# A change to a kernel

A Trainium2 kernel in Tile. Each change is traced through the code before it is run; then its result is given, and at the end why.

## The kernel

This version passes the check below. Lines that stand in the diff are not repeated here, as marked.

~~~python
from collections import deque
from contextlib import ExitStack
import concourse.bass as bass
import concourse.tile as tile
from concourse import mybir
from concourse.masks import make_identity, make_upper_triangular
from concourse._compat import with_exitstack
F32 = mybir.dt.float32
BF16 = mybir.dt.bfloat16
I32 = mybir.dt.int32
AF = mybir.ActivationFunctionType
ALU = mybir.AluOpType
AX = mybir.AxisListType
PSUM = bass.MemoryType.PSUM
P = 128
TS = 16
SC = 4
NS = 2
NH = 4
@with_exitstack
def kernel_body(
    ctx: ExitStack,
    tc: tile.TileContext,
    x: bass.AP,
    h0: bass.AP,
    w_ih: bass.AP,
    w_hh: bass.AP,
    b_ih: bass.AP,
    b_hh: bass.AP,
    w_gate: bass.AP,
    w_gate_up: bass.AP,
    w_down: bass.AP,
    w_sh_gate_up: bass.AP,
    w_sh_down: bass.AP,
    out: bass.AP,
):
    nc = tc.nc
    B, T, D = x.shape
    G3 = w_ih.shape[1]
    E = w_gate.shape[1]
    IM = w_down.shape[1]
    ISH = w_sh_down.shape[0]
    NQ = D // P
    NB = T // TS
    NSH = ISH // IM
    NF = IM // P
    assert B * TS == P and D == 512 and G3 == 3 * D and IM == 256 and ISH % IM == 0
    NTOK = B * T
    NT = (2 * NTOK - E) // P + E
    NM = NTOK // P
    NW = NQ + NF
    assert NT <= P and E * NW == 2 * 2 * 3 * NQ
    const = ctx.enter_context(tc.tile_pool(name="const", bufs=1))
    wts = ctx.enter_context(tc.tile_pool(name="wts", bufs=1))
# ... lines 55 to 115 stand in the diff
    seeds_n = const.tile([P, SC, P], F32, name="seeds_n")
    seed_hn = const.tile([P, P], F32, name="seed_hn")
    states = [const.tile([P, NQ, 32], F32, name=f"hT_{i}") for i in range(NH)]
    for st in [*seeds, seeds_n, seed_hn, *states]:
        nc.vector.memset(st, 0.0)
    tri = const.tile([P, P], BF16, name="tri")
    make_upper_triangular(nc, tri, val=1.0, diag=False)
    ones = const.tile([P, P], BF16, name="ones")
    nc.gpsimd.memset(ones, 1.0)
    before = const.tile([P, E, E], F32, name="before")
    upto = const.tile([P, E, E], F32, name="upto")
    nc.gpsimd.memset(before, 0.0)
    nc.gpsimd.memset(upto, 0.0)
    for e in range(E):
        if e:
            nc.gpsimd.memset(before[:, e, 0:e], 1.0)
        nc.gpsimd.memset(upto[:, e, 0 : e + 1], 1.0)
    def counting(name, n, base, step, channel):
        i = const.tile([P, n], I32, name=f"{name}_i")
        nc.gpsimd.iota(i, [[step, n]], base=base, channel_multiplier=channel)
        f = const.tile([P, n], F32, name=name)
        nc.vector.tensor_copy(f, i)
        return f
    part = counting("part", 1, 0, 0, 1)
    first_place = counting("first_place", E, 0, NTOK, 0)
    full = counting("full", NM, 0, P, 0)
    behind = counting("behind", 1, P - 1, 0, -1)
    ahead = counting("ahead", 1, 1 - P, 0, 1)
    row_of = counting("row_of", 1, 0, 0, 1)
    seq_i = const.tile([P, 1], I32, name="seq_i")
    nc.gpsimd.iota(seq_i, [[0, 1]], base=0, channel_multiplier=1)
    nc.vector.tensor_scalar(seq_i, seq_i, TS.bit_length() - 1, None, ALU.arith_shift_right)
    nc.vector.tensor_scalar(seq_i, seq_i, T - TS, None, ALU.mult)
# ... lines 149 to 154 stand in the diff
            dram.tile([4, B, TS, P], F32, name=f"gid_n_{i}"),
            dram.tile([4, B, TS, 2 * P], F32, name=f"gid_rz_{i}"),
# ... lines 157 to 177 stand in the diff
    lanes = we[:, 1, 1, 0:P].bitcast(I32)
# ... lines 179 to 217 stand in the diff
        def part(cols, last):
            issue(cols)
            if last and end is not None:
                end()
        return (
            MM,
            lambda: part(slice(0, D), True),
            [(MM / 2, lambda i=i: part(HALVES[i], i == 1)) for i in range(2)],
        )
    def project(k, g):
        box = {}
        def issue(q, cols):
            if q == 0 and cols.start == 0:
# ... lines 231 to 265 stand in the diff
        nT_of[c] = two.tile([P, SC, NQ, 32], F32, tag="nT", name=f"nT_{c}", bufs=1)
        nc.vector.transpose(
            nT_of[c].rearrange("p t q b -> p (t q b)"), seeds_n.rearrange("p t a -> p (t a)")
        )
    nT_of = {}
    def open_gate(n, g):
        if n >= T:
            return
# ... lines 274 to 293 stand in the diff
                    )
        def turned(g):
            gT = state.tile([P, NQ, 32], F32, tag=f"{g}T", name=f"{g}T_{n}")
            nc.vector.transpose(gT.rearrange("p a b -> p (a b)"), banks[g][:, 0:P])
            return gT[:, :, 0:B]
        def made(name):
            return state.tile([P, NQ, B], F32, tag=name, name=f"{name}_{n}")
        gr = turned("r")
        r = made("r")
        nc.scalar.activation(r, gr, AF.Sigmoid)
        open_gate(n + 1, "r")
        gn = turned("n")
        nt = made("nt")
        nc.vector.tensor_tensor(nt, gn, r, ALU.mult)
        open_gate(n + 1, "n")
        nc.vector.tensor_tensor(nt, nT_of[c][:, ts, :, 0:B], nt, ALU.add)
        nn = made("nn")
        nc.scalar.activation(nn, nt, AF.Tanh)
        gz = turned("z")
        z = made("z")
        nc.scalar.activation(z, gz, AF.Sigmoid)
        open_gate(n + 1, "z")
        hn = made("hn")
# ... lines 317 to 336 stand in the diff
        of_j = lg.unsqueeze(1).broadcast_to([P, E, E])
        of_e = lg.unsqueeze(2).broadcast_to([P, E, E])
        gt = two.tile([P, E, E], F32, tag="gt", name=f"gt_{k}", bufs=1)
        eq = two.tile([P, E, E], F32, tag="eq", name=f"eq_{k}", bufs=1)
        nc.vector.tensor_tensor(gt, of_j, of_e, ALU.is_gt)
        nc.vector.tensor_tensor(eq, of_j, of_e, ALU.is_equal)
        nc.vector.tensor_tensor(eq, eq, before, ALU.mult)
        nc.vector.tensor_tensor(gt, gt, eq, ALU.add)
        rank = two.tile([P, E], F32, tag="rank", name=f"rank_{k}")
        nc.vector.tensor_reduce(rank, gt, AX.X, ALU.add)
        rank_of[k] = rank
    def weigh(k):
        lg, rank = lg_of.pop(k), rank_of.pop(k)
        ch = two.tile([P, 2, E], F32, tag="ch", name=f"ch_{k}")
        for i in range(2):
            nc.vector.tensor_scalar(ch[:, i, :], rank, float(i), None, ALU.is_equal)
        any_ = two.tile([P, E], BF16, tag="any", name=f"any_{k}")
        nc.vector.tensor_tensor(any_, ch[:, 0, :], ch[:, 1, :], ALU.add)
        any_of[k] = any_
        gap8 = two.tile([P, E], F32, tag="gap8", name=f"gap8_{k}")
        nc.vector.tensor_tensor(gap8, ch[:, 0, :], ch[:, 1, :], ALU.subtract)
        nc.vector.tensor_tensor(gap8, gap8, lg, ALU.mult)
        gap = two.tile([P, 1], F32, tag="gap", name=f"gap_{k}")
        nc.vector.tensor_reduce(gap, gap8, AX.X, ALU.add)
        w2 = two.tile([P, 2], F32, tag="w2", name=f"w2_{k}")
        nc.scalar.activation(w2[:, 0:1], gap, AF.Sigmoid)
        nc.scalar.activation(w2[:, 1:2], gap, AF.Sigmoid, scale=-1.0)
        chosen[k] = ch
        weight_of[k] = w2
    def weigh_all(k):
        ch, w2 = chosen.pop(k), weight_of.pop(k)
        comb = said_0[:, :, 1]
        nc.vector.tensor_scalar(comb, ch[:, 0, :], w2[:, 0:1], None, ALU.mult)
        nc.vector.scalar_tensor_tensor(comb, ch[:, 1, :], w2[:, 1:2], comb, ALU.mult, ALU.add)
        nc.vector.tensor_scalar(
            said_0[:, :, 0], row_of.broadcast_to([P, E]), 0.0, None, ALU.add
        )
# ... lines 374 to 382 stand in the diff
            last = two.tile([P, E], F32, tag="last", name="last", bufs=1)
            nc.vector.tensor_scalar(last, any_, ahead, behind, ALU.mult, ALU.add)
            pl = two.tile([P, E], I32, tag="pl_0", name="pl_0", bufs=1)
            nc.vector.tensor_tensor(pl, place, last, ALU.add)
            nc.vector.tensor_copy(count, any_)
        else:
            ch, w2 = chosen.pop(k), weight_of.pop(k)
            nc.vector.tensor_tensor(ch, ch, place.unsqueeze(1).broadcast_to([P, 2, E]), ALU.mult)
            plf = two.tile([P, 2], F32, tag="plf", name=f"plf_{k}")
            nc.vector.tensor_reduce(plf, ch, AX.X, ALU.add)
            pl = two.tile([P, 2], I32, tag="pl", name=f"pl_{k}")
            nc.vector.tensor_copy(pl, plf)
            nc.vector.tensor_scalar(
                said[k % 2][:, :, 0], row_of.broadcast_to([P, 2]), float(k * TS), None, ALU.add
            )
            nc.vector.tensor_copy(said[k % 2][:, :, 1], w2)
            nc.vector.tensor_tensor(count, count, any_, ALU.add)
        places_of[k] = pl
    def enter(k, i):
        pl = places_of[k]
        nc.gpsimd.indirect_dma_start(
            out=listed.rearrange("r p v -> (r p) v"),
            out_offset=bass.IndirectOffsetOnAxis(ap=pl[:, i : i + 1], axis=0),
            in_=(said[k % 2] if k else said_0)[:, i, :],
# ... lines 407 to 419 stand in the diff
    def lay_tiles(part_no):
        if part_no == 0:
            ps = ps_mm.tile([P, E], F32, tag="mm", name="cntp")
# ... lines 423 to 429 stand in the diff
                full.unsqueeze(1).broadcast_to([P, E, NM]),
                ALU.is_gt,
            )
            nt = small([E], "nte")
            nc.vector.tensor_reduce(nt, more, AX.X, ALU.add)
            ee = small([E, E], "ee")
            nc.vector.tensor_tensor(ee, upto, nt.unsqueeze(1).broadcast_to([P, E, E]), ALU.mult)
            cum = small([E], "cum")
            nc.vector.tensor_reduce(cum, ee, AX.X, ALU.add)
            past = small([E], "past")
            nc.vector.tensor_scalar(past, cum, part, None, ALU.is_le)
            ex = small([1], "ex")
            nc.vector.tensor_reduce(ex, past, AX.X, ALU.add)
            spread = small([NT], "spread", BF16)
            nc.vector.tensor_scalar(spread, ident[:, 0:NT], ex, None, ALU.mult)
            nc.vector.tensor_tensor(past, past, nt, ALU.mult)
            no = small([1], "no")
            nc.vector.tensor_reduce(no, past, AX.X, ALU.add)
            nc.vector.tensor_tensor(no, part, no, ALU.subtract)
# ... lines 449 to 455 stand in the diff
                in_=listed.rearrange("r p v -> r (p v)"),
                in_offset=bass.IndirectOffsetOnAxis(ap=at, axis=0),
            )
            laid.update(spread=spread, got=got)
        elif part_no == 1:
            ps = ps_mm.tile([P, NT], F32, tag="mm", name="exp")
            nc.tensor.matmul(ps, ones, laid["spread"], start=True, stop=True)
            steer = small([NT], "steer", I32)
            nc.vector.tensor_scalar(steer, ps, float(E - 1), None, ALU.min)
            laid["steer"] = steer
        else:
            ps = for_transposes([2, P], "listp")
            for v in range(2):
                nc.tensor.transpose(ps[:, v, :], laid["got"][:, :, v], ident)
            row = small([NT], "row", I32)
            nc.vector.tensor_copy(row, ps[:, 0, 0:NT])
            share = small([NT], "share")
            nc.vector.tensor_copy(share, ps[:, 1, 0:NT])
            laid.update(row=row, share=share)
    po_of = {}
    def gated(ps, act):
        nc.scalar.activation(act, ps[:, 0:IM], AF.Sigmoid)
# ... lines 478 to 489 stand in the diff
        def turn():
# ... lines 491 to 565 stand in the diff
        if i < NT:
            xr_of[i] = xpool.tile([P, D], F32, tag="x", name=f"xr_{i}")
            nc.gpsimd.indirect_dma_start(
                out=xr_of[i],
                out_offset=None,
                in_=rows.rearrange("b t d -> (b t) d"),
                in_offset=bass.IndirectOffsetOnAxis(ap=laid["row"][:, i : i + 1], axis=0),
            )
    def tile_unit(i):
        box = {}
        def before_():
            ps = for_transposes([NQ, P], f"xrTp_{i}")
            xr = xr_of.pop(i)
            for q in range(NQ):
                nc.tensor.transpose(ps[:, q, :], xr[:, q * P : (q + 1) * P], ident)
            xrT = two.tile([P, NQ, P], F32, tag="xrT", name=f"xrT_{i}")
            nc.scalar.copy(xrT, ps)
            box["xrT"] = xrT
            fetch_rows(i + 2)
        def weights(w):
            if "e" not in box:
                box["e"] = nc.values_load(
                    laid["steer"][0:1, i : i + 1],
                    engines=(mybir.EngineType.PE,),
                    min_val=0,
# ... lines 591 to 597 stand in the diff
            if f == NF - 1:
                y = two.tile([P, D], F32, tag="y", name=f"y_{i}")
                nc.vector.tensor_scalar(
                    y, box["y"], laid["share"][:, i : i + 1], None, ALU.mult
                )
                nc.gpsimd.indirect_dma_start(
                    out=out.rearrange("b t d -> (b t) d"),
                    out_offset=bass.IndirectOffsetOnAxis(
                        ap=laid["row"][:, i : i + 1], axis=0
                    ),
                    in_=y,
                    in_offset=None,
                    compute_op=ALU.add,
                )
        return unit(
            f"t{i}",
            box,
            lambda q: box["xrT"][:, q, :],
# ... lines 616 to 696 stand in the diff
            step(n)
            if (n + 1) % SC == 0 and n + 1 < T:
                turn_seeds((n + 1) // SC)
                if (n + 1) // SC + NS - 1 < T // SC:
                    load_seeds((n + 1) // SC + NS - 1)
            for _, work in at.get(t, ()):
                work()
            if loads and (k < 2 or k == NB - 1 or t % 2):
                loads.popleft()()
# ... lines 706 to 748 stand in the diff
    "L0_ffn_w_gate", "L0_ffn_w_gate_up", "L0_ffn_w_down", "L0_ffn_w_sh_gate_up", "L0_ffn_w_sh_down",
]
_OUTS = [((8, 256, 512), "float32")]
def kernel(**inputs):
    import numpy as _np
    import concourse.bacc as _bacc
    import concourse.tile as _tile
    from concourse import mybir as _mybir
    from concourse.bass_utils import run_bass_kernel_spmd as _run
    nc = _bacc.Bacc("TRN2", target_bir_lowering=False, num_devices=1)
    arrays, args = {}, []
    for name in _INS:
        a = _np.ascontiguousarray(inputs[name])
        arrays[f"in_{name}_dram"] = a
        args.append(nc.dram_tensor(f"in_{name}_dram", a.shape, _mybir.dt.from_np(a.dtype), kind="ExternalInput").ap())
    for i, (shape, dtype) in enumerate(_OUTS):
        dt = _mybir.dt.from_np(_np.dtype(dtype))
        args.append(nc.dram_tensor(f"out_{i}_dram", shape, dt, kind="ExternalOutput").ap())
    with _tile.TileContext(nc) as tc:
        kernel_body(tc, *args)
    r = _run(nc, [arrays], core_ids=[0])
    return r.results[0]["out_0_dram"]
~~~

## The check

Each version is built for the chip and then run in the instruction-level simulator with its race detector on. The run must end, and the outputs must be finite and agree with the reference within bounds. A version can fail by a data race, a semaphore race, a deadlock, NaN or inf, wrong values, a read of memory that it has not written, or a refusal by the build. The simulator fills memory that was never written with NaN and refuses most reads of bytes that still belong to an earlier tile. Tile gives a tile its slot at its first write; tiles of one tag take their slots in the order in which the code first writes them, while other ready work may be reordered; a deadlock over slots is found when the kernel is built. The race detector takes semaphore waits and drains, with what follows from them, as order. Queue order serves between TensorE's matmuls and transposes, except in the row-tile case below; on another engine it does not order a compute instruction's write after an earlier compute instruction's read, whatever the distance. It also counts as data races, when nothing orders them, two engines on one PSUM bank and 32-partition quadrant, reads included; two matmuls from different row tiles of one tiling mode into one bank and quadrant; and two Pool instructions in which different Q7 cores both read or both write the same 16 partitions, the cores being counted from each operand's start partition. A wait on an engine's compute instruction covers its earlier compute instructions. Most reads of SBUF or PSUM bytes last written under another tensor's name are refused, padding included.

## Change 1, to the kernel above

~~~diff
--- before.py
+++ after.py
@@ -55,61 +55,74 @@
     xpool = ctx.enter_context(tc.tile_pool(name="xpool", bufs=3))
     state = ctx.enter_context(tc.tile_pool(name="state", bufs=1))
     two = ctx.enter_context(tc.tile_pool(name="two", bufs=2))
-    three = ctx.enter_context(tc.tile_pool(name="three", bufs=2))
+    three = ctx.enter_context(tc.tile_pool(name="three", bufs=3))
     dram = ctx.enter_context(tc.tile_pool(name="dram", bufs=1, space=bass.MemoryType.DRAM))
     ps_gru = ctx.enter_context(tc.tile_pool(name="ps_gru", bufs=1, space=PSUM))
     ps_mm = ctx.enter_context(tc.tile_pool(name="ps_mm", bufs=3, space=PSUM))
-    ps_t = ctx.enter_context(tc.tile_pool(name="ps_t", bufs=1, space=PSUM))
-    ps_o = ctx.enter_context(tc.tile_pool(name="ps_o", bufs=1, space=PSUM))
+    ps_o = ctx.enter_context(tc.tile_pool(name="ps_o", bufs=2, space=PSUM))
     ctx.enter_context(tc.manual_schedule())
     x_tiles = {}
-    def load_x(k, queue=nc.sync):
-        xt = xpool.tile([P, D], F32, tag="x", name=f"x_{k}")
-        queue.dma_start(xt, x[:, k * TS : (k + 1) * TS, :])
+    NG = 4
+    def by_turns(t_, k):
+        v = t_.rearrange("(g c) t (j m) -> j c t g m", c=2, j=4)[:, :, k * TS : (k + 1) * TS]
+        return [(slice(32 * j + TS * c, 32 * j + TS * (c + 1)), v[j, c]) for j in range(4) for c in range(2)]
+    def load_x(k, queues=(nc.sync,)):
+        xt = xpool.tile([P, NG, P], F32, tag="x", name=f"x_{k}")
+        for i, (ps, src) in enumerate(by_turns(x, k)):
+            queues[i % len(queues)].dma_start(xt[ps], src)
         x_tiles[k] = xt
-    load_x(0)
+    def by_state(w):
+        v = w.rearrange("(j q i) n -> j i q n", j=4, i=32)
+        return [(slice(32 * j, 32 * j + 32), v[j]) for j in range(4)]
+    load_x(0, (nc.sync, nc.scalar))
     we = wts.tile([P, E, NW, D], F32, name="we")
     wih = we[:, E - 2 : E].rearrange("p e w n -> p (e w n)").rearrange("p (q n) -> p q n", q=NQ)
     whh = we[:, E - 4 : E - 2].rearrange("p e w n -> p (e w n)").rearrange("p (q n) -> p q n", q=NQ)
-    for g in range(3):
-        nc.sync.dma_start(
-            wih[:, :, g * D : (g + 1) * D],
-            w_ih[:, g * D : (g + 1) * D].rearrange("(q p) n -> p q n", p=P),
-        )
     bias = const.tile([P, G3], F32, name="bias")
     bias_row = we[0:1, 0, 0:3].rearrange("p w n -> p (w n)")
+    bias_h = we[0:1, 0, 3:5].rearrange("p w n -> p (w n)")
     nc.scalar.dma_start(bias_row, b_ih.unsqueeze(0))
-    bias_h = we[0:1, 0, 3:5].rearrange("p w n -> p (w n)")
     nc.scalar.dma_start(bias_h, b_hh[0 : 2 * D].unsqueeze(0))
+    for g in range(3):
+        cols = slice(g * D, (g + 1) * D)
+        for ps, src in by_state(w_ih[:, cols]):
+            nc.sync.dma_start(wih[ps, :, cols], src)
     h = state.tile([P, NQ, 32], F32, name="h")
     nc.vector.memset(h, 0.0)
-    h0v = h0.rearrange("b (q j i) -> b j q i", q=NQ, j=4)
+    h0v = h0.rearrange("b (j q i) -> b j q i", q=NQ, j=4)
     for j in range(4):
         nc.scalar.dma_start(h[32 * j : 32 * j + B], h0v[:, j])
     load_x(1)
-    for q in range(NQ):
-        nc.sync.dma_start(whh[:, q, :], w_hh[q * P : (q + 1) * P, :])
-    wg = wts.tile([P, NQ, E], F32, name="wg")
+    for g in (0, 2, 1):
+        cols = slice(g * D, (g + 1) * D)
+        for ps, src in by_state(w_hh[:, cols]):
+            nc.sync.dma_start(whh[ps, :, cols], src)
+    wg = wts.tile([P, NQ, 32], F32, name="wg")
+    nc.vector.memset(wg, 0.0)
     wsu = [wts.tile([P, NQ, 2, IM], F32, name=f"wsu_{c}") for c in range(NSH)]
     wsd = [wts.tile([P, NF, D], F32, name=f"wsd_{c}") for c in range(NSH)]
     loads = deque()
-    def load(tile_, src):
-        loads.append(lambda: nc.gpsimd.dma_start(tile_, src))
+    def load(*parts):
+        def issue():
+            for tile_, src in parts:
+                nc.gpsimd.dma_start(tile_, src)
+        loads.append(issue)
     def load_shared():
-        load(wg, w_gate.rearrange("(q p) e -> p q e", p=P))
-        up = w_sh_gate_up.rearrange("(q p) (two c f) -> p q two c f", p=P, two=2, f=IM)
+        load(*((wg[ps, :, 0:E], src) for ps, src in by_state(w_gate)))
+        up = w_sh_gate_up.rearrange("d (two c f) -> two c d f", two=2, f=IM)
         down = w_sh_down.rearrange("(c f p) n -> c p f n", p=P, f=NF)
         for c in range(NSH):
             for two_i in range(2):
-                for q in range(0, NQ, 2):
-                    load(wsu[c][:, q : q + 2, two_i, :], up[:, q : q + 2, two_i, c, :])
+                parts = [(wsu[c][ps, :, two_i, :], src) for ps, src in by_state(up[two_i, c])]
+                load(*parts[:2])
+                load(*parts[2:])
             for f in range(NF):
-                load(wsd[c][:, f, :], down[c][:, f, :])
+                load((wsd[c][:, f, :], down[c][:, f, :]))
     def load_expert(e):
         for q in range(NQ):
-            load(we[:, e, q, :], w_gate_up[e, q * P : (q + 1) * P, :])
+            load((we[:, e, q, :], w_gate_up[e, q * P : (q + 1) * P, :]))
         for f in range(NF):
-            load(we[:, e, NQ + f, :], w_down[e, f * P : (f + 1) * P, :])
+            load((we[:, e, NQ + f, :], w_down[e, f * P : (f + 1) * P, :]))
     ident = const.tile([P, P], F32, name="ident")
     make_identity(nc, ident)
     seeds = [const.tile([P, SC, 2 * P], F32, name=f"seeds_{i}") for i in range(NS)]
@@ -149,6 +162,10 @@
     nc.vector.tensor_tensor(row_of, row_of, seq_i, ALU.add)
     said_0 = const.tile([P, E, 2], F32, name="said_0")
     said = [const.tile([P, 2, 2], F32, name=f"said_{i}") for i in range(1, 3)]
+    sel = const.tile([P, E], F32, name="sel")
+    nc.vector.tensor_reduce(
+        sel, ident.rearrange("p (q x) -> p x q", q=4)[:, 0:E, :], AX.X, ALU.add
+    )
     gi = const.tile([P, 4, 3, P], F32, name="gi")
     gi_dram = [
         [
@@ -157,21 +174,17 @@
         ]
         for i in range(NB)
     ]
+    nc.vector.tensor_tensor(bias_row[:, 0 : 2 * D], bias_row[:, 0 : 2 * D], bias_h, ALU.add)
     one = we[0:1, 2, 0, 0:P]
     nc.vector.memset(one, 1.0)
     def spread_bias(g):
         ps = ps_mm.tile([P, D], F32, tag="mm", name=f"biasp_{g}")
         cols = slice(g * D, (g + 1) * D)
-        nc.tensor.matmul(ps, one, bias_row[:, cols], start=True, stop=(g == 2))
-        if g < 2:
-            nc.tensor.matmul(ps, one, bias_h[:, cols], start=False, stop=True)
+        nc.tensor.matmul(ps, one, bias_row[:, cols], start=True, stop=True)
         nc.scalar.copy(bias[:, cols], ps)
-    b_hn = b_hh[2 * D : G3].rearrange("(q j i) -> j q i", q=NQ, j=4)
+    b_hn = b_hh[2 * D : G3].rearrange("(j m) -> j m", j=4)
     for j in range(4):
-        nc.gpsimd.dma_start(
-            seed_hn[32 * j : 32 * j + B].rearrange("p (q i) -> p q i", i=32),
-            b_hn[j].partition_broadcast(B),
-        )
+        nc.gpsimd.dma_start(seed_hn[32 * j : 32 * j + B], b_hn[j].partition_broadcast(B))
     rows = dram.tile([B, T, D], F32, name="rows")
     listed = dram.tile([E * NM + 1, P, 2], F32, name="listed")
     vacant = we[:, 1, 0].rearrange("p (l v) -> p l v", v=2)[:, 0:P]
@@ -179,39 +192,39 @@
     nc.gpsimd.iota(lanes, [[T, B], [1, TS]], base=0, channel_multiplier=0)
     nc.vector.memset(vacant[:, :, 1], 0.0)
     nc.vector.tensor_copy(vacant[:, :, 0], lanes)
-    nc.gpsimd.dma_start(listed[0 : E * NM], vacant)
-    nc.gpsimd.dma_start(listed[E * NM : E * NM + 1], vacant[0:1])
+    load((listed[0 : E * NM], vacant), (listed[E * NM : E * NM + 1], vacant[0:1]))
     banks = {g: ps_gru.tile([P, D], F32, name=f"ps_{g}") for g in "rnz"}
     for bank in banks.values():
         nc.tensor.matmul(
             bank[:, 0:P], seeds[0][:, 0, 0:P], seeds[0][:, 0, 0:P], start=True, stop=True
         )
     xT_of = {}
-    by_groups = [True]
     spare = deque()
     def for_transposes(shape, name):
-        if by_groups[0]:
-            return ps_t.tile([P, *shape], F32, tag="tp", name=name)
         spare.rotate(-1)
         n = shape[0] * (shape[1] if len(shape) > 1 else 1)
         bank = spare[0][:, 0:n]
         return bank if len(shape) == 1 else bank.rearrange("p (a b) -> p a b", b=shape[1])
     def transpose_x(k):
-        ps = for_transposes([NQ, P], f"xTp_{k}")
-        for q in range(NQ):
-            nc.tensor.transpose(ps[:, q, :], x_tiles[k][:, q * P : (q + 1) * P], ident)
-        xT = two.tile([P, NQ, P], F32, tag="xrT", name=f"xT_{k}")
-        nc.scalar.copy(xT, ps)
+        xT = two.tile([P, NG, NQ, 32], F32, tag="xrT", name=f"xT_{k}")
+        nc.vector.transpose(
+            xT.rearrange("p g q s -> p (g q s)"), x_tiles.pop(k).rearrange("p g m -> p (g m)")
+        )
         xT_of[k] = xT
-        x_tiles.pop(k)
         if k + 2 < NB:
             load_x(k + 2)
     def multiply(ps, lhs, rhs, start, stop):
-        for c in range(4) if by_groups[0] else (slice(0, P),):
-            rows_ = slice(32 * c, 32 * c + 32) if by_groups[0] else c
+        for c in range(4):
             nc.tensor.matmul(
-                ps[rows_], lhs[:, rows_], rhs, start=start, stop=stop, skip_group_check=True
-            )
+                ps[32 * c : 32 * c + 32],
+                lhs(c),
+                rhs,
+                start=start,
+                stop=stop,
+                skip_group_check=True,
+            )
+    def columns(t_):
+        return lambda c: t_[:, 32 * c : 32 * c + 32]
     MM, TR = 0.86, 0.12
     HALVES = (slice(0, D // 2), slice(D // 2, D))
     def matmul_piece(issue, end=None):
@@ -231,35 +244,36 @@
                 box["ps"] = ps_mm.tile([P, D], F32, tag="mm", name=f"gip_{k}_{g}")
             multiply(
                 box["ps"][:, cols],
-                xT_of[k][:, q, :],
+                lambda c: xT_of[k][:, c, q, :],
                 wih[:, q, g * D + cols.start : g * D + cols.stop],
                 start=(q == 0 and cols.start == 0),
                 stop=(q == NQ - 1 and cols.stop == D),
             )
         def end():
             nc.vector.tensor_tensor(
-                gi[:, :, g, :].rearrange("p j (q i) -> p j q i", i=32),
-                box["ps"].rearrange("p (q j i) -> p j q i", j=4, i=32),
-                bias[:, g * D : (g + 1) * D].rearrange("p (q j i) -> p j q i", j=4, i=32),
+                gi[:, :, g, :],
+                box["ps"].rearrange("p (j m) -> p j m", j=4),
+                bias[:, g * D : (g + 1) * D].rearrange("p (j m) -> p j m", j=4),
                 ALU.add,
             )
             if g > 0:
                 to = gi_dram[k][g % 2].rearrange("j b t n -> (b t) j n")
+                projected.add((k, "rzn"[g]))
                 if g == 1:
                     nc.sync.dma_start(to.rearrange("p j (a n) -> p j a n", a=2), gi[:, :, 0:2, :])
                 else:
                     nc.sync.dma_start(to, gi[:, :, 2, :])
-                    projected.add(k)
         return [
             matmul_piece(lambda cols, q=q: issue(q, cols), end if q == NQ - 1 else None)
             for q in range(NQ)
         ]
     projected = set()
-    def load_seeds(c):
+    def load_seeds(c, of="nz"):
         k, o = divmod(c * SC, TS)
-        assert k in projected
         steps = slice(o, o + SC)
-        for tile_, src in zip((seeds_n, seeds[c % NS]), gi_dram[k]):
+        for g in of:
+            assert (k, g) in projected
+            tile_, src = (seeds_n, gi_dram[k][0]) if g == "n" else (seeds[c % NS], gi_dram[k][1])
             for j in range(4):
                 nc.sync.dma_start(tile_[32 * j : 32 * j + B], src[j, :, steps, :])
     def turn_seeds(c):
@@ -274,20 +288,22 @@
         c, t = divmod(n, SC)
         src = {"r": seeds[c % NS][:, t, 0:P], "z": seeds[c % NS][:, t, P : 2 * P], "n": seed_hn}
         nc.scalar.copy(banks[g][:, 0:P], src[g])
-    whh_v = whh.rearrange("p q (a j i) -> p q a j i", j=4, i=32)
+    whh_v = whh.rearrange("p q (a j m) -> p q a j m", a=3, j=4)
     hc_of = {}
+    def hc_of_block(k):
+        return hc_of[k // 2][:, NG * (k % 2) : NG * (k % 2) + NG]
     def step(n):
         k, t = divmod(n, TS)
         c, ts = divmod(n, SC)
         hT, new = states[n % NH], states[(n + 1) % NH][:, :, 0:B]
         for g, bank in banks.items():
-            lo = "rzn".index(g) * NQ
+            a = "rzn".index(g)
             for q in range(NQ):
                 for j in range(4):
                     nc.tensor.matmul(
-                        bank[32 * j : 32 * j + B, 0:P].rearrange("p (a i) -> p a i", i=32),
+                        bank[32 * j : 32 * j + B, 0:P],
                         hT[:, q, 0:B],
-                        whh_v[:, q, lo : lo + NQ, j, :],
+                        whh_v[:, q, a, j, :],
                         start=False,
                         stop=(q == NQ - 1),
                         skip_group_check=True,
@@ -317,20 +333,29 @@
         nc.vector.tensor_tensor(hn, hT[:, :, 0:B], nn, ALU.subtract)
         nc.vector.tensor_tensor(hn, z, hn, ALU.mult)
         nc.vector.tensor_tensor(new, nn, hn, ALU.add)
-        if t == 0:
-            hc_of[k] = two.tile([P, NQ, P], F32, tag="hc", name=f"hc_{k}")
+        if t == 0 and k % 2 == 0:
+            hc_of[k // 2] = two.tile([P, 2 * NG, NQ, 32], F32, tag="hc", name=f"hc_{k // 2}")
         nc.gpsimd.tensor_copy(
-            hc_of[k].rearrange("p q (b t) -> p q b t", t=TS)[:, :, :, t], new
+            hc_of_block(k).rearrange("p g q (c t) -> p q g c t", t=TS)[:, :, :, :, t],
+            new.rearrange("p q (g c) -> p q g c", c=2),
         )
     lg_of, rank_of, any_of, places_of, chosen, weight_of = {}, {}, {}, {}, {}, {}
     count = const.tile([P, E], BF16, name="count")
     def choose(k):
-        hc = hc_of[k]
-        ps = ps_mm.tile([P, E], F32, tag="mm", name=f"lgp_{k}")
+        hc = hc_of_block(k)
+        ps = ps_mm.tile([P, P + E], F32, tag="mm", name=f"lgp_{k}")
         for q in range(NQ):
-            nc.tensor.matmul(ps, hc[:, q, :], wg[:, q, :], start=(q == 0), stop=(q == NQ - 1))
+            nc.tensor.matmul(
+                ps[32 * q : 32 * q + 32, 0:P], wg[:, q, :], hc[:, :, q, :], start=True, stop=True
+            )
+        parts = two.tile([P, P], F32, tag="parts", name=f"parts_{k}", bufs=1)
+        nc.scalar.copy(parts, ps[:, 0:P])
+        lg_of[k] = ps, parts
+    def sum_logits(k):
+        ps, parts = lg_of[k]
+        multiply(ps[:, P : P + E], columns(parts), sel, start=True, stop=True)
         lg = two.tile([P, E], F32, tag="lg", name=f"lg_{k}")
-        nc.scalar.copy(lg, ps)
+        nc.scalar.copy(lg, ps[:, P : P + E])
         lg_of[k] = lg
     def order_experts(k):
         lg = lg_of[k]
@@ -374,9 +399,9 @@
     def give_places(k):
         any_ = any_of.pop(k)
         ps = ps_mm.tile([P, E], F32, tag="mm", name=f"posp_{k}")
-        nc.tensor.matmul(ps, tri, any_, start=True, stop=(k == 0))
+        multiply(ps, columns(tri), any_, start=True, stop=(k == 0))
         if k:
-            nc.tensor.matmul(ps, ones, count, start=False, stop=True)
+            multiply(ps, columns(ones), count, start=False, stop=True)
         place = two.tile([P, E], F32, tag="place", name=f"place_{k}")
         nc.vector.tensor_tensor(place, ps, first_place, ALU.add)
         if k == 0:
@@ -407,13 +432,12 @@
             in_offset=None,
         )
     def send_rows(k):
-        hc = hc_of[k]
-        ps = for_transposes([D], f"hrp_{k}")
-        for q in range(NQ):
-            nc.tensor.transpose(ps[:, q * P : (q + 1) * P], hc[:, q, :], ident)
-        hr = two.tile([P, D], F32, tag="y", name=f"hr_{k}")
-        nc.scalar.copy(hr, ps)
-        nc.sync.dma_start(rows[:, k * TS : (k + 1) * TS, :], hr)
+        hr = two.tile([P, NG, P], F32, tag="y", name=f"hr_{k}")
+        nc.vector.transpose(
+            hr.rearrange("p g m -> p (g m)"), hc_of_block(k).rearrange("p g q s -> p (g q s)")
+        )
+        for ps, dst in by_turns(rows, k):
+            nc.sync.dma_start(dst, hr[ps])
     laid = {}
     def small(shape, tag, dtype=F32):
         return two.tile([P, *shape], dtype, tag=tag, name=tag, bufs=1)
@@ -423,7 +447,7 @@
             nc.tensor.matmul(ps, ones, count, start=True, stop=True)
             cnt = small([E], "cnt")
             nc.vector.tensor_copy(cnt, ps)
-            more = small([E, NM], "more")
+            more = small([E, NM], "parts")
             nc.vector.tensor_tensor(
                 more,
                 cnt.unsqueeze(2).broadcast_to([P, E, NM]),
@@ -449,7 +473,7 @@
             nc.vector.scalar_tensor_tensor(no, ex, float(NM), no, ALU.mult, ALU.add)
             at = small([1], "at", I32)
             nc.vector.tensor_scalar(at, no, float(E * NM), None, ALU.min)
-            got = small([P, 2], "got")
+            got = small([P, 2], "nT")
             nc.gpsimd.indirect_dma_start(
                 out=got.rearrange("i p v -> i (p v)"),
                 out_offset=None,
@@ -478,12 +502,12 @@
         nc.vector.tensor_tensor(act, ps[:, 0:IM], act, ALU.mult)
         nc.vector.tensor_tensor(act, ps[:, IM : 2 * IM], act, ALU.mult)
     def unit(name, box, lhs, w_up, w_down_, done, before_):
-        def up(q, cols):
-            if q == 0 and cols.start == 0:
+        def up(q):
+            if q == 0:
                 box["ps"] = ps_mm.tile([P, 2 * IM], F32, tag="mm", name=f"gu_{name}")
-            nc.tensor.matmul(
-                box["ps"], lhs(q), w_up(q), start=(q == 0), stop=(q == NQ - 1)
-            )
+            nc.tensor.matmul(box["ps"], lhs(q), w_up(q), start=(q == 0), stop=(q == NQ - 1))
+            if q == NQ - 1:
+                up_end()
         def up_end():
             box["act"] = three.tile([P, IM], F32, tag="act", name=f"act_{name}")
             gated(box["ps"], box["act"])
@@ -491,75 +515,67 @@
             ps = for_transposes([NF, P], f"actTp_{name}")
             for f in range(NF):
                 nc.tensor.transpose(ps[:, f, :], box["act"][:, f * P : (f + 1) * P], ident)
-            actT = two.tile([P, NF, P], F32, tag="actT", name=f"actT_{name}")
+            actT = two.tile([P, NF, P], F32, tag="again", name=f"actT_{name}")
             nc.scalar.copy(actT, ps)
             box["actT"] = actT
-        def down(f, cols):
-            done(f, cols, box["actT"][:, f, :], w_down_(f)[:, cols])
+        def down(f):
+            done(f, box["actT"][:, f, :], w_down_(f))
         return (
-            [(NQ * TR, before_)] if before_ else [],
-            [
-                matmul_piece(lambda cols, q=q: up(q, cols), up_end if q == NQ - 1 else None)
-                for q in range(NQ)
-            ],
-            [(NF * TR, turn)],
-            [matmul_piece(lambda cols, f=f: down(f, cols)) for f in range(NF)],
-        )
-    def into_block(k, order, n):
-        def done(f, cols, lhs, rhs):
-            first = order == 0 and f == 0 and cols.start == 0
-            if first:
-                po_of[k] = ps_o.tile([P, D], F32, tag="po", name=f"po_{k}")
-            last = order == n - 1 and f == NF - 1 and cols.stop == D
-            multiply(po_of[k][:, cols], lhs, rhs, start=first, stop=last)
-            if last:
-                xt = again.pop(k)
-                nc.vector.tensor_tensor(xt, po_of.pop(k), xt, ALU.add)
-                nc.sync.dma_start(out[:, k * TS : (k + 1) * TS, :], xt)
-        return done
+            [before_],
+            [lambda q=q: up(q) for q in range(NQ)],
+            [turn],
+            [lambda f=f: down(f) for f in range(NF)],
+        )
     again = {}
     def load_again(k):
         again[k] = two.tile([P, D], F32, tag="again", name=f"again_{k}")
         nc.sync.dma_start(again[k], x[:, k * TS : (k + 1) * TS, :])
-    def shared_unit(k, c, n):
+    def shared_unit(m, u, n):
+        c, f = divmod(u, NF)
         box = {}
-        def up(m, qs):
-            if m == 0 and qs[0] == 0:
-                box["ps"] = ps_mm.tile([P, 2 * NF, P], F32, tag="mm", name=f"gu_s{c}_{k}")
-            two_i, f = divmod(m, NF)
+        def up(two_i, qs):
+            if two_i == 0 and qs[0] == 0:
+                box["ps"] = ps_mm.tile([P, 2, 2 * P], F32, tag="mm", name=f"gu_s{u}_{m}")
             for q in qs:
                 for g in range(4):
                     fs = slice(f * P + 32 * g, f * P + 32 * g + 32)
                     nc.tensor.matmul(
-                        box["ps"][32 * g : 32 * g + 32, m, :],
+                        box["ps"][32 * g : 32 * g + 32, two_i, :],
                         wsu[c][:, q, two_i, fs],
-                        hc_of[k][:, q, :],
-                        start=(m == 0 and q == 0),
+                        hc_of[m][:, :, q, :],
+                        start=(two_i == 0 and q == 0),
                         stop=(q == NQ - 1),
                         skip_group_check=True,
                     )
-            if m == 2 * NF - 1 and qs[-1] == NQ - 1:
-                box["act"] = three.tile([P, NF, P], F32, tag="act", name=f"act_s{c}_{k}")
-                gated(box["ps"].rearrange("p m t -> p (m t)"), box["act"].rearrange("p f t -> p (f t)"))
-        def up_piece(m):
+            if two_i == 1 and qs[-1] == NQ - 1:
+                box["act"] = three.tile([P, 2 * P], F32, tag="act", name=f"act_s{u}_{m}")
+                gated(box["ps"].rearrange("p two t -> p (two t)"), box["act"])
+        def up_piece(two_i):
             half = NQ // 2
             parts = (range(half), range(half, NQ))
             return (
                 MM,
-                lambda: up(m, range(NQ)),
-                [(MM / 2, lambda qs=qs: up(m, qs)) for qs in parts],
-            )
-        into = into_block(k, c, n)
+                lambda: up(two_i, range(NQ)),
+                [(MM / 2, lambda qs=qs: up(two_i, qs)) for qs in parts],
+            )
+        def down(b, cols):
+            k = 2 * m + b
+            if u == 0 and cols.start == 0:
+                po_of[k] = ps_o.tile([P, D], F32, tag="po", name=f"po_{k}")
+            multiply(
+                po_of[k][:, cols],
+                columns(box["act"][:, b * P : (b + 1) * P]),
+                wsd[c][:, f, cols],
+                start=(u == 0 and cols.start == 0),
+                stop=(u == n - 1 and cols.stop == D),
+            )
+            if u == n - 1 and cols.stop == D:
+                xt = again.pop(k)
+                nc.vector.tensor_tensor(xt, po_of.pop(k), xt, ALU.add)
+                nc.sync.dma_start(out[:, k * TS : (k + 1) * TS, :], xt)
         return (
-            [],
-            [up_piece(m) for m in range(2 * NF)],
-            [],
-            [
-                matmul_piece(
-                    lambda cols, f=f: into(f, cols, box["act"][:, f, :], wsd[c][:, f, cols])
-                )
-                for f in range(NF)
-            ],
+            [up_piece(two_i) for two_i in range(2)],
+            [matmul_piece(lambda cols, b=b: down(b, cols)) for b in range(2)],
         )
     xr_of = {}
     def fetch_rows(i):
@@ -591,7 +607,7 @@
                     max_val=E - 1,
                 )
             return we[:, bass.ds(box["e"], 1), w, :].rearrange("p o n -> p (o n)")
-        def done(f, cols, lhs, rhs):
+        def done(f, lhs, rhs):
             if f == 0:
                 box["y"] = ps_mm.tile([P, D], F32, tag="mm", name=f"yp_{i}")
             nc.tensor.matmul(box["y"], lhs, rhs, start=(f == 0), stop=(f == NF - 1))
@@ -616,81 +632,86 @@
             lambda q: weights(q),
             lambda f: weights(NQ + f),
             done,
-            before_=before_,
+            before_,
         )
     queue = deque()
     under_way = {"up": None, "turn": None}
-    def feed(stages):
+    down_later = deque()
+    def feed_shared(m, u):
+        up, down = shared_unit(m, u, NSH * NF)
+        queue.extend(up)
+        down_later.append(down)
+        if len(down_later) > 2:
+            queue.extend(down_later.popleft())
+    def run_tile(stages):
         last, oldest = under_way["up"], under_way["turn"]
         ups = last[1] if last else []
-        if ups:
-            queue.extend(stages[0] if stages else [])
-        queue.extend(ups[: NQ // 2])
-        queue.extend(oldest[2] if oldest else [])
-        queue.extend(ups[NQ // 2 :])
-        queue.extend(oldest[3] if oldest else [])
-        if not ups:
-            queue.extend(stages[0] if stages else [])
+        for work in [
+            *(stages[0] if stages else []),
+            *ups[: NQ // 2],
+            *(oldest[2] if oldest else []),
+            *ups[NQ // 2 :],
+            *(oldest[3] if oldest else []),
+        ]:
+            work()
         under_way.update(up=stages, turn=last)
-    def feed_at_once(stages):
-        assert not stages[0] and under_way["up"] is None
-        under_way["up"] = stages
-        feed(None)
-    def fill():
-        while queue:
-            queue.popleft()[1]()
     transpose_x(0)
+    nc.vector.transpose(states[0].rearrange("p q b -> p (q b)"), h.rearrange("p q i -> p (q i)"))
     for g in range(3):
         pieces = project(0, g)
         for piece in pieces[:-1]:
             piece[1]()
         spread_bias(g)
         pieces[-1][1]()
-    nc.vector.transpose(states[0].rearrange("p q b -> p (q b)"), h.rearrange("p q i -> p (q i)"))
-    for c in range(NS):
-        load_seeds(c)
-        if c == 0:
-            turn_seeds(0)
-    for g in banks:
-        open_gate(0, g)
+        if g > 0:
+            load_seeds(0, "nzn"[g])
+    turn_seeds(0)
+    load_seeds(1)
     load_shared()
     projections = deque()
-    projections.append((NQ * TR, lambda: transpose_x(1)))
+    projections.append((0, lambda: transpose_x(1)))
     for k in range(1, NB):
         for g in range(3):
             projections.extend(project(k, g))
             if g == 1 and k + 1 < NB:
-                projections.append((NQ * TR, lambda k=k: transpose_x(k + 1)))
-    PROJECT = 12 * MM + NQ * TR
-    for _ in range(1 + 2 * NQ):
+                projections.append((0, lambda k=k: transpose_x(k + 1)))
+    for _ in range(1 + NQ):
         projections.popleft()[1]()
+    for g in banks:
+        open_gate(0, g)
     for k in range(NB):
         at = {}
         def when(t, cost, work):
             at.setdefault(t, []).append((cost, work))
         if k > 0:
-            steps_ = ((choose, 0.95), (order_experts, 0), (weigh, 0), (give_places, 0.1), (send_rows, 0.5))
+            steps_ = (
+                (choose, 0.25), (sum_logits, 0.25), (order_experts, 0), (weigh, 0),
+                (give_places, 0.25), (send_rows, 0),
+            )
             for t, (f, cost) in enumerate(steps_):
                 when(t, cost, lambda f=f, k=k: f(k - 1))
             if k == 1:
-                when(3, 0, lambda k=k: weigh_all(k - 1))
+                when(4, 0, lambda k=k: weigh_all(k - 1))
             for i in range(2 if k > 1 else E):
-                when(i + 4, 0, lambda k=k, i=i: enter(k - 1, i))
-            when(6, 0, lambda k=k: load_again(k - 1))
+                when(5 + i if k > 1 else 5 + 4 * i // 3, 0, lambda k=k, i=i: enter(k - 1, i))
+        if k > 1 and k % 2:
+            for b in (3, 2):
+                when(6, 0, lambda k=k, b=b: load_again(k - b))
         if k == 2:
             for e in range(E - 4):
                 load_expert(e)
         if k == NB - 1:
             for e in (E - 2, E - 1):
                 load_expert(e)
-        quota = 2.6 * PROJECT if k == 0 else sum(p[0] for p in projections) / max(1, NB - 1 - k)
+        quota = 33 * MM if k < 2 else sum(p[0] for p in projections) / max(1, NB - 1 - k)
         while projections and quota > 0:
             quota -= projections[0][0]
             queue.append(projections.popleft())
         assert k == NB - 1 or len(projections) <= 13 * (NB - 2 - k), "the next block's are made"
-        if k > 0:
-            for c in range(NSH):
-                feed_at_once(shared_unit(k - 1, c, NSH))
+        if k > 1:
+            half = NSH * NF // 2
+            for u in range(half):
+                feed_shared(k // 2 - 1, half * (k % 2) + u)
         over = 0.0
         for t in range(TS):
             n = k * TS + t
@@ -706,43 +727,48 @@
             later_on = sum(cost for s, pieces in at.items() if s >= t for cost, _ in pieces)
             room = (sum(p[0] for p in queue) + later_on) / (TS - t) - over
             room -= sum(cost for cost, _ in at.get(t, ()))
-            while queue and room > 0.25 * MM:
+            while queue and (room > 0.25 * MM or queue[0][0] == 0):
                 if len(queue[0]) > 2 and room < 0.75 * MM:
                     queue.extendleft(reversed(queue.popleft()[2]))
                 piece = queue.popleft()
                 piece[1]()
                 room -= piece[0]
             over = -room if t < TS - 1 else 0.0
-        fill()
-    by_groups[0] = False
+        while queue:
+            queue.popleft()[1]()
     spare.extend(banks.values())
     k = NB - 1
-    load_again(k)
+    for b in range(2):
+        load_again(k - 1 + b)
     assert not loads
     for e in (E - 4, E - 3):
         load_expert(e)
     routing = [
-        (0, choose), (0, order_experts), (0, weigh), (4 * MM, give_places),
-        (4 * MM, lambda k: enter(k, 0)), (4 * MM, lambda k: enter(k, 1)), (6 * MM, send_rows),
-        (7 * MM, lambda k: lay_tiles(0)), (12 * MM, lambda k: lay_tiles(1)),
-        (20 * MM, lambda k: lay_tiles(2)),
-        (20 * MM, lambda k: fetch_rows(0)), (20 * MM, lambda k: fetch_rows(1)),
+        (0, choose), (MM, sum_logits), (2 * MM, order_experts), (2 * MM, weigh), (5 * MM, give_places),
+        (5 * MM, lambda k: enter(k, 0)), (5 * MM, lambda k: enter(k, 1)), (6 * MM, send_rows),
+        (7 * MM, lambda k: lay_tiles(0)), (14 * MM, lambda k: lay_tiles(1)),
+        (22 * MM, lambda k: lay_tiles(2)),
+        (22 * MM, lambda k: fetch_rows(0)), (22 * MM, lambda k: fetch_rows(1)),
     ]
-    for c in range(NSH):
-        feed_at_once(shared_unit(k, c, NSH))
+    for u in range(NSH * NF):
+        feed_shared(k // 2, u)
+    while down_later:
+        queue.extend(down_later.popleft())
     spent = 0.0
     while queue or routing:
         while routing and (spent >= routing[0][0] or not queue):
             routing.pop(0)[1](k)
-        piece = queue.popleft()
-        piece[1]()
-        spent += piece[0]
+        if queue:
+            piece = queue.popleft()
+            piece[1]()
+            spent += piece[0]
         if loads:
             loads.popleft()()
     assert not loads
-    for u in [*(tile_unit(i) for i in range(NT)), None, None]:
-        feed(u)
-        fill()
+    for i in range(NT):
+        run_tile(tile_unit(i))
+    for _ in range(2):
+        run_tile(None)
     assert not any(under_way.values())
 _INS = [
     "x", "cond_2048", "L0_cond_W_ih", "L0_cond_W_hh", "L0_cond_b_ih", "L0_cond_b_hh",
~~~

### Trace

1. The diff, in order.
 - Pools: `three` goes from 2 to 3 bufs; `ps_t` is dropped; `ps_o` goes from 1 to 2.
 - `load_x`: eight DMAs through `by_turns` into `[P, NG, P]`.
 - Weights: `by_state` layout for `wih`, `whh`, `wg`, `wsu`; `wg` is padded to 32 columns.
 - `load` takes several pairs; the `listed` fill joins `loads`.
 - `sel` is new; the bias add moves to DVE; `seed_hn` uses `(j m)`.
 - `transpose_x` and `send_rows` go to DVE; `multiply` takes a callable.
 - `projected` is keyed by gate; `load_seeds` takes `of`; `whh_v` becomes `a j m`.
 - `hc` holds two blocks; `choose` splits, with `sum_logits` after it.
 - Tags: `more` on "parts", `got` on "nT", `actT` on "again".
 - Shared units work on a pair of blocks, with `down_later`; `run_tile` replaces `feed`.
 - `load_again` moves to odd k (two at once), plus two in the tail.

2. PSUM banks: `ps_gru` 3 + `ps_mm` 3 + `ps_o` 2 = 8. The 8 banks of the Trainium skill's PSUM page are just filled, as before (3+3+1+1).

3. Is the permuted state consistent? With `NW` = 4+2 = 6, E = 48/6 = 8. `h` holds index j·128+q·32+i at partition 32j+b, column (q,i); the 32x32 block transpose puts it at 32j+i, slot q, column b. `by_state` places weight rows j·128+q·32+i at partition 32j+i, slot q, so contraction agrees. `whh_v[:, q, a, j, :]` yields columns j·128+m at rows 32j..32j+7, and `turned` puts them back at 32j+i, slot q. Gates agree.

4. `xt[32j+16c+t, g, 32q+i]` transposes to `xT[32j+i, g, q, 16c+t]`; column g·32+16c+t equals b·16+t with b = 2g+c. So `xT_of[k][:, c, q, :]` writes token rows 32c onward, matching the `(b t)` store into `gi_dram`. `send_rows` inverts it through the same `by_turns`. Closed.

5. Seeds: `(k, "z")` is added at g = 1 and `(k, "n")` at g = 2. The prologue calls `load_seeds(0, "z")` and then `"n"`, `turn_seeds(0)` consumes `seeds_n`, and then `load_seeds(1)` overwrites it. At n = 11 chunk 4 needs block 1: eight of its matmul pieces remain at the start, and about two run per step (33 over 16), so the assert holds.

6. `choose`: `wg[:, q, :]` has M = 32, giving rows 32q..32q+31, one quadrant per q, each with its own `start`. All 128 rows are written, the padded columns of `wg` being memset. `parts` copies them; `sel[32q+x, e]` is 1 for x = e, so the second product sums over q. Its `start=True` clears bits, not the data, after `parts` has been copied out. The `lgp` slot stays live from t = 0 to t = 1. At most a couple of pieces come between, and the `ps_mm` tag has three slots, so no third pending tile is forced. Closed.

7. `listed`: the fill is the first entry of `loads`, popped at k = 0, t = 0; the first `enter` is at k = 1 and the overwrite of `we[:, 1]` is at k = 2. Closed.

8. Shared up: `ps` is `[P, 2, 256]`, one bank. Per quadrant `start` is set only at `two_i == 0, q == 0`, so the second half overwrites on clear bits. `hc_of[m]` is a full pair by k = 2m+2, and its slot is next needed at k = 2m+4, after the up pieces drained at the end of k = 2m+3. `act`: at the end of up_u, acts u-2, u-1 and u are alive, three slots. `po`: two tiles per pair, and pair m's last downs precede pair m+1's first. These close.

9. `again`: tag "again" in `two`, two slots. How many are live? `when(6, ..., load_again(k - b))` at odd k loads a pair: k = 3 loads 0 and 1. The consumer is `down` with `u == n - 1`:
   `xt = again.pop(k)`, then the add, then `nc.sync.dma_start(out[...], xt)`.
 But `if len(down_later) > 2: queue.extend(down_later.popleft())` leaves the last two units of a pair waiting. With n = NSH·2 units, pair 0's last two stay back when k = 3 ends and are pushed by the feeds of pair 1, at k = 4 when half is 2. NSH is not printed; for two or more shared chunks the next pair loads at k = 5, t = 6, after consumption.

10. Last trip: at k = 15, t = 6, `load_again(12)` and `load_again(13)` take both slots. The block feeds pair 6, units half..n-1. When it ends, `while queue: queue.popleft()[1]()` drains `queue`, not `down_later`, which still holds units n-2 and n-1 of pair 6. So neither again_12 nor again_13 has been read.

11. The tail then runs, before any further feed:
   `for b in range(2): load_again(k - 1 + b)`
 This first writes again_14 and again_15 in a tag whose two slots belong to again_12 and again_13. Their release needs the DVE adds and the out DMAs of pair 6, pushed only by the later `feed_shared(k // 2, u)` with u = 0 and 1, or by the final `while down_later`. No earlier line frees them.

12. Is that wait a cycle? `load_again` issues on `nc.sync`, and so does the store `nc.sync.dma_start(out[:, k * TS ...], xt)` that releases again_12. `tc.manual_schedule()` is entered, and the code interleaves pieces by hand, so the sync queue would hold load 14, load 15, ..., store 12. Load 14 waits for the slot, the slot waits for store 12, store 12 sits behind load 14. The escape would be a scheduler moving store 12 in front; nothing printed shows that under a manual schedule. In the old code a single unit lagged and one block was loaded at a time, so block 13's tile was consumed during k = 15 and two slots sufficed.

13. Remaining places: "parts" reused by `more` comes after the last `sum_logits`; "nT" reused by `got` comes after the last step and fills every partition by the gather; `actT` in "again" comes after the tail's shared work. `hc` writes in `step` are partition plus three dims, with equal shapes `[q, g, c]`. SBUF grows by roughly 2.5 KiB per partition; the total cannot be formed.

14. Weighing: layouts, banks and accumulation hold. The one standing fault is the slot cycle on "again" at the start of the tail, which exists for any NSH and would be met while the kernel is built. The forecast is a deadlock; the remaining doubt is whether the schedule could let the store pass the load.

Verdict before the run: it deadlocks (chance of passing: 14 in 100).

### Result

The version deadlocked.

~~~text
DeadlockException: Deadlock detected!
Tile again_14_24281 (needed by I-24282, InstDMACopy from kernel.py::532) is waiting for a slot of tag 'again' of pool 'two' (bufs=2); all of that tag's slots are held by again_12_23505, again_13_23507.
If the tiles on a line above must be live at the same time, raise bufs= for their tag or give some of them another tag.
  line 793, in kernel: with _tile.TileContext(nc) as tc:
~~~

## Trying a fix

Steps 10 to 12 found this: `again_14` wants a slot of tag 'again' (bufs=2), held by `again_12` and `again_13`, whose readers still wait in `down_later`. The repair must issue both loads after pair 6's eighth tail piece and before pair 7's last downs, without another buffer.

~~~diff
--- before.py
+++ after.py
@@ -739,6 +739,4 @@
     spare.extend(banks.values())
     k = NB - 1
-    for b in range(2):
-        load_again(k - 1 + b)
     assert not loads
     for e in (E - 4, E - 3):
@@ -747,5 +745,7 @@
         (0, choose), (MM, sum_logits), (2 * MM, order_experts), (2 * MM, weigh), (5 * MM, give_places),
         (5 * MM, lambda k: enter(k, 0)), (5 * MM, lambda k: enter(k, 1)), (6 * MM, send_rows),
-        (7 * MM, lambda k: lay_tiles(0)), (14 * MM, lambda k: lay_tiles(1)),
+        (7 * MM, lambda k: lay_tiles(0)),
+        (9 * MM, lambda k: load_again(k - 1)), (9 * MM, lambda k: load_again(k)),
+        (14 * MM, lambda k: lay_tiles(1)),
         (22 * MM, lambda k: lay_tiles(2)),
         (22 * MM, lambda k: fetch_rows(0)), (22 * MM, lambda k: fetch_rows(1)),
~~~

The tail's first eight pieces are two ups and two downs of two pieces each; pieces 7 and 8 issue the adds and stores of blocks 12 and 13. At 9 * MM the loads follow them on `nc.sync`. Even for n = 2 the readers are pieces 11 and 12. No space or live tile is added. A later slot wait or a data race that the deadlock hid remains the risk, moderate because the change is large. Chance of passing: 82 in 100.

The patched version passed the check.

The run confirms that the loads at `9 * MM` clear the slot deadlock; it gives no result on a chip. The patch cures the fault: the last readers of both slots come first. The message itself offers a higher bufs, which was not tried here. Both loads need not follow the eighth piece: the seventh issues the last readers of `again_12`, so `again_14` may be loaded right after it, and only `again_15` has to wait for the eighth.

## Why change 1 failed

The end of each block drains `queue`, not `down_later`, so with two slots each load that the tail issues on `nc.sync` under `tc.manual_schedule()`, the queue of the releasing stores, has to stand behind the piece that issues the held down of one of the two tiles. Standing behind the feeds is not enough, for they only put the downs into `queue`.

The kernel before the change loaded one block at a time and had consumed block 13's tile during k = 15.

On a chip. The build stops while the instructions are being ordered, so no program exists and nothing reaches a chip.

The trace in hindsight. Steps 9 to 11 decided it, and the message bears them out.

Step 11 is false in "or by the final `while down_later`". n is NSH·2, at least 2, so the feeds u = 0 and 1 always push those two units; the final loop pushes only pair 7's.

Step 12 has the order that closes the cycle: under `tc.manual_schedule()` the sync queue keeps the written order ("store 12 sits behind load 14"); the message names only the slots. Its doubt is settled as far as the build goes: no reordering freed a slot. Moving the two loads alone was enough for the patched version to pass, so the layouts, banks and accumulation that the trace accepted gave no second failure. Recounts hold: 8 PSUM banks, and SBUF growth of 2464 bytes for "roughly 2.5 KiB".

To carry over. When a change delays a tile's reader in a software queue or loads more tiles at a time, follow the last loop trip into the tail: count the tag's slots against tiles whose readers are still held back. Where no slot is left, check that all readers of at least one of those tiles are issued before the next first write of that tag.
